# A change to a kernel

A Trainium2 kernel in raw Bass. Each change is traced through the code before it is run; then its result is given, and at the end why.

## The inputs

From the reference program:

~~~python
kernel_name = 'mk_adj_ffn_d2_adj_r2_84ea00'
~~~

The reference program's inputs, by name, type and shape:

~~~text
x: float32 [128, 64, 128]
adj: float32 [128, 64, 64]
L0_gnn_weight: float32 [128, 128]
L0_gnn_bias: float32 [128]
L0_ffn_Wr: float32 [128, 8]
L0_ffn_W1s: float32 [128, 512]
L0_ffn_b1s: float32 [512]
L0_ffn_W2s: float32 [512, 128]
L0_ffn_b2s: float32 [128]
L0_ffn_W1p: float32 [8, 128, 512]
L0_ffn_b1p: float32 [8, 512]
L0_ffn_W2p: float32 [8, 512, 128]
L0_ffn_b2p: float32 [8, 128]
L1_gnn_W1: float32 [5, 128, 256]
L1_gnn_b1: float32 [5, 256]
L1_gnn_W2: float32 [5, 256, 128]
L1_gnn_b2: float32 [5, 128]
L1_gnn_fusion_w: float32 [5]
L1_ffn_Wg: float32 [8, 128]
L1_ffn_bg: float32 [8]
L1_ffn_W1: float32 [8, 512, 128]
L1_ffn_b1: float32 [8, 512]
L1_ffn_W2: float32 [8, 128, 512]
L1_ffn_b2: float32 [8, 128]
~~~

## The kernel

This version passes the check below. Parts that the changes do not touch are left out, as marked.

~~~python
from contextlib import ExitStack
import numpy as np
import concourse.bass as bass
from concourse import mybir
F32 = mybir.dt.float32
F16 = mybir.dt.float16
BF16 = mybir.dt.bfloat16
I32 = mybir.dt.int32
U32 = mybir.dt.uint32
ALU = mybir.AluOpType
ACT = mybir.ActivationFunctionType
AX = mybir.AxisListType.X
ABSMAX = bass.bass_isa.ReduceOp.absmax
P = 128
D = 128
NODES = 64
GRAPHS = 128
TOKENS = GRAPHS * NODES
SUBS = TOKENS // P
NG = 2
GSUB = SUBS // NG
BSUB = 4
GBLK = GSUB // BSUB
EXPERTS = 8
HID = 512
CH = HID // P
TS = 256
TSUB = TS // P
TILES = -(-(2 * GSUB * P // TS + EXPERTS - 1) // 4) * 4
STILES = GSUB * P // TS
GROWS = TILES * TS
# ... lines 32 to 36 left out
QB = 4
QR = QB * LIVE
GQ = GRAPHS // NG // QB
QH = GQ // 2
GHID = 256
NE = [EXPERTS + 1, EXPERTS]
WP = 2 * HID
def pieces(layer):
    n = NE[layer] * HID
    return [(k, o, min(WP, n - o)) for k in range(2) for o in range(0, n, WP)]
def need(eng, sem, value):
    if not isinstance(value, int) or value > 0:
        eng.wait_ge(sem, value)
def loop(eng, n, unroll, step, head=False, tail=False):
    lo = unroll if head else 0
    hi = n - unroll if tail else n
    for i in range(lo):
        step(i, i)
    if hi > lo:
        with eng.Fori(lo // unroll, hi // unroll) as q:
            for j in range(unroll):
                step(q * unroll + j, j)
    for i in range(max(hi, lo), n):
        step(i, i % unroll)
# ... lines 61 to 64 left out
def build(nc, ctx, t, out):
    def sb(name, shape, dt=F32):
        return ctx.enter_context(nc.sbuf_tensor("sb_" + name, shape, dt))
    def sem(name):
        return ctx.enter_context(nc.semaphore(name))
    sorted_rows = [nc.dram_tensor(f"sorted_rows{g}", (GROWS, 2 * D), F16, kind="Internal").ap() for g in range(NG)]
    expert_rows = [nc.dram_tensor(f"expert_rows{g}", (GROWS, D), F32, kind="Internal").ap() for g in range(NG)]
    ident = sb("ident", [P, P])
    ident16 = sb("ident16", [P, P], F16)
# ... lines 74 to 77 left out
    tileno = sb("tileno", [1, TILES])
    ones_row = sb("ones_row", [1, P])
    zeros = sb("zeros", [P, 512], F16)
    X = sb("X", [P, SUBS, D])
    R = sb("R", [P, SUBS, 2 * D], F16)
    W1h = sb("W1h", [P, NE[0] * HID], F16)
# ... lines 84 to 91 stand in the diff
    Rh = sb("Rh", [P, 2, EXPERTS], F16)
    Rl = sb("Rl", [P, 2, EXPERTS], F16)
    gate_bias = sb("gate_bias", [P, EXPERTS])
    big = sb("big", [P, 2, 4])
    pw = sb("pw", [P, 2, 4])
    sc = sb("sc", [P, 2, 4])
# ... lines 98 to 113 left out
    RT = [sb(f"RT{b}", [P, 2, BSUB * P], F16) for b in range(2)]
# ... lines 115 to 129 left out
    POS = [sb(f"POS{g}", [P, 2 * GSUB], U32) for g in range(NG)]
    PW = [sb(f"PW{g}", [P, 2, GSUB]) for g in range(NG)]
    expd = sb("expd", [P, GSUB])
    den = sb("den", [P, GSUB])
    tcmp = sb("tcmp", [1, TILES, EXPERTS])
    texp = sb("texp", [1, TILES])
    EXP = [sb(f"EXP{g}", [1, TILES], I32) for g in range(NG)]
    XR = [sb(f"XR{b}", [P, TSUB, 2 * D], F16) for b in range(4)]
    BB = [sb(f"BB{b}", [P, CH + D]) for b in range(4)]
    BBs = sb("BBs", [P, CH + D])
# ... lines 140 to 147 stand in the diff
    gW2 = sb("gW2", [P, NGRP, 2, D])
    gb1 = sb("gb1", [P, NGRP, 2])
# ... lines 150 to 157 left out
    qst = sb("qst", [P, GQ, 8])
    qv = sb("qv", [P, GQ, NGRP + 1])
    qp = sb("qp", [P, GQ, NGRP + 1])
    deg = sb("deg", [P, GQ, NGRP])
    isz = sb("isz", [P, GQ, NGRP])
    dinv = sb("dinv", [P, GQ, NGRP])
    xqn = [sb(f"xqn{b}", [P, D]) for b in range(2)]
    qaT = sb("qaT", [P, NGRP, QR])
    s2 = sb("s2", [P, NGRP, D])
    qt2 = sb("qt2", [P, NGRP, D])
# ... lines 168 to 174 stand in the diff
          for x in [xs[b][:].rearrange("p s d -> p (s d)") for b in range(2)]
          + [RT[b][:].rearrange("p h t -> p (h t)").bitcast(F32) for b in range(2)]]
    h1T = aT2[:].rearrange("p b n -> p (b n)")[:, 0:2 * NGRP * QR].rearrange("p (c g n) -> p c g n", c=2, g=NGRP)
    qt = xn2[:].rearrange("p b s d -> p (b s) d")[:, 0:NGRP, :]
    bk = [ctx.enter_context(nc.psum_tensor(f"bank{k}", [P, 512], F32)) for k in range(8)]
    ld_small = sem("small_loaded")
    ld_w = [sem(f"weights_loaded{k}") for k in range(2)]
    s_const = sem("constants_made")
    s_vconst = sem("vector_constants_made")
    s_zero = sem("sorted_rows_zeroed")
    s_rmax = sem("router_reduced")
    s_rall = sem("router_max_everywhere")
    s_rscale = sem("router_scaled")
    s_fusx = sem("fusion_exp")
    s_prep = sem("prep_reduced")
    s_prepall = sem("prep_max_everywhere")
    s_scale = sem("weights_scales_ready")
    s_whi = sem("weights_hi_ready")
    s_wfree = sem("weights_piece_used")
    ld_b1 = sem("hidden_biases_loaded")
# ... lines 195 to 212 left out
    s_rank = sem("ranks_ready")
    s_diff = sem("logit_difference")
# ... lines 215 to 221 stand in the diff
    s_act = sem("hidden_activated")
    s_hh = sem("hidden_hi")
    s_hl = sem("hidden_split")
    s_yp = sem("expert_out_ready")
# ... lines 226 to 251 left out
    s_half = sem("half_combined")
    block = ctx.enter_context(nc.Block())
# ... lines 254 to 260 stand in the diff
        return [p for p in PHASES[:PHASES.index(phase)] if p[0] in kinds]
    def t0(phase):
        return sum(STILES if p[0] == "S" else TILES for p in before("SE", phase))
    def r0(phase):
        return len(before("E", phase)) * TILES // 4
    def c0(layer, g):
        return (layer * NG + g) * GSUB
    def q0(g):
# ... lines 269 to 274 stand in the diff
        sp.dma_start(rstage[:, 0, :], t["wr0"]).then_inc(ld_small, 16)
        sp.dma_start(rstage[:, 1, :], t["wr1"]).then_inc(ld_small, 16)
# ... lines 277 to 279 left out
        sp.dma_start(gate_bias[:], t["bg"].broadcast_to([P, EXPERTS])).then_inc(ld_small, 16)
        sp.dma_start(fw[:], t["fusion"].broadcast_to([P, NGRP])).then_inc(ld_small, 16)
        sp.dma_start(gb2[:].rearrange("p g d -> p (g d)"), t["gb2"].broadcast_to([P, NGRP * D])).then_inc(ld_small, 16)
        sp.dma_start(gb1[:], t["gb1"]).then_inc(ld_small, 16)
        sp.dma_start(BBs[:], t["bb0"][EXPERTS]).then_inc(ld_small, 16)
# ... lines 285 to 288 left out
        def load_block(g):
            def step(i, j):
                b = j % 2
                blk = g * GBLK + i
                need(sp, s_at, a0(0, g) + i - 1)
                for h in range(2):
                    hs = slice(h * NODES, (h + 1) * NODES)
                    sp.dma_start(AB[b][hs, :, hs],
                                 t["adjT2"][bass.ds(blk * BSUB, BSUB), hs, :].rearrange("s m n -> m s n")
                                 ).then_inc(ld_a[b], 16)
                sp.dma_start(X[:, bass.ds(blk * BSUB, BSUB), :],
# ... lines 300 to 319 stand in the diff
                         ).then_inc(s_out, 16)
        def routed(phase):
            _, layer, g = phase
            base, ride = t0(phase), rides.get(phase)
            bb = t["bb0"] if layer == 0 else t["bb1"]
            def load_rows(i, j):
                need(sp, s_tt, base + i - 3)
                sp.dma_start(XR[j][:], sorted_rows[g][bass.ds(i * TS, TS), :].rearrange("(s p) d -> p s d", p=P)
                             ).then_inc(s_xr[j], 16)
# ... lines 329 to 335 stand in the diff
                             ytmp[j][:]).then_inc(s_st[j], 16)
            def step(i, j):
                if not isinstance(i, int) or i + 4 < TILES:
                    load_rows(i + 4, j)
                store(i, j)
                if not isinstance(i, int) or i + 4 < TILES:
                    load_biases(i + 4, j)
            sp.wait_ge(s_route, layer * NG + g + 1)
            sp.wait_ge(s_scat[g], 16 * 2 * GSUB * (layer + 1))
# ... lines 345 to 352 stand in the diff
                    if ride and ride[0] == 1:
                        store_sub(*ride, (q - 1) * 4 + j)
            for i in range(TILES - 4, TILES):
                step(i, i % 4)
        def store_group(layer, g):
            loop(sp, GSUB, 4, lambda i, j: store_sub(layer, g, i))
        def quad_rows(g, half, k):
            rows = slice(k % 2 * NODES, k % 2 * NODES + LIVE)
            sub = g * GSUB + half * QH * 2 + k // 2
            return X[rows, sub:sub + 2 * QH - 1:2, :], xq[k * LIVE:(k + 1) * LIVE, half * QH:(half + 1) * QH, :]
        def quads(g):
            sp.wait_ge(s_comb, c0(0, g) + GSUB)
            if g == 0:
                sp.wait_ge(s_hl, 2 * t0(("Q", 1, 0)))
                for b in range(2):
                    sp.wait_ge(s_st[b], 16 * len(before("E", ("Q", 1, 0))) * TILES // 4)
            for half in range(2):
# ... lines 370 to 374 left out
                r = (g * GQ + half * QH) * QR
# ... lines 376 to 381 stand in the diff
                    sp.dma_start(rows, quad).then_inc(s_qst[half], 16)
            for half in range(2):
                sp.wait_ge(s_qst[half], 16 * QB * (g + 1))
# ... lines 385 to 393 stand in the diff
                quads(g)
            elif kind == "C":
                store_group(layer, g)
        sp.wait_ge(s_out, 16 * SUBS)
    @block.gpsimd
# ... lines 399 to 405 stand in the diff
        nc.gpsimd.memset(ones_row[:], 1.0)
        nc.gpsimd.memset(neghalf[:], -0.5)
        nc.gpsimd.iota(rankkey[:], pattern=[[-1, EXPERTS]], base=EXPERTS, channel_multiplier=0,
# ... lines 409 to 420 stand in the diff
        def rstds(layer, g):
# ... lines 422 to 424 left out
            def step(i, j, last=False):
                n = a0(layer, g) + i
                root(1, n, j % 2)
                if layer == 0 and not last:
                    root(0, n + 2, j % 2)
# ... lines 430 to 432 left out
            loop(pool, GBLK - 2, 2, step)
            for i in range(GBLK - 2, GBLK):
# ... lines 435 to 451 stand in the diff
        def gather(layer, g, s):
            need(pool, s_comb, c0(layer, g) + s - 3)
            for k in range(2):
                c = k * GSUB + s
                nc.gpsimd.indirect_dma_start(G[s % 4][:, k, :], None, expert_rows[g],
                                             bass.IndirectOffsetOnAxis(ap=POS[g][:, c:c + 1], axis=0)
                                             ).then_inc(s_g[s % 4], 16)
        def roots(g, half):
            qs = slice(half * QH, (half + 1) * QH)
# ... lines 461 to 463 left out
        for phase in PHASES:
            kind, layer, g = phase
# ... lines 466 to 473 stand in the diff
            elif kind == "Q":
# ... lines 475 to 488 left out
            elif kind == "E" and phase in rides:
# ... lines 490 to 495 stand in the diff
                    gather(layer, g, s)
    @block.scalar
    def _(act):
# ... lines 499 to 501 left out
        def blocks(layer, g):
            def aggregated(i, b):
                n = a0(layer, g) + i
                act.wait_ge(s_at, n + 1)
                need(act, s_conv, n - 1)
                nc.scalar.activation(aT[b][:], bk[2 + b][:], ACT.Copy).then_inc(s_atc, 1)
            def step(i, j, last=False):
                b = j % 2
                n = a0(layer, g) + i
                act.wait_ge(s_rt, n + 1)
                need(act, s_log, n - 1)
                nc.scalar.activation(RT[b][:].rearrange("p h t -> p (h t)"), bk[5 + b][:].bitcast(F16), ACT.Copy
                                     ).then_inc(s_rtc, 1)
                if layer == 0 and not last:
                    aggregated(i + 2, b)
# ... lines 517 to 519 left out
            loop(act, GBLK - 2, 2, step, head=(layer, g) == (0, 0))
            for i in range(GBLK - 2, GBLK):
                step(i, i, last=True)
# ... lines 523 to 537 stand in the diff
            def step(i, j):
                b = j % 2
                n = base + i
                act.wait_ge(s_tt, n + 1)
                need(act, s_h, 2 * (n - 1))
                nc.scalar.activation(XTt[b][:].rearrange("p h t -> p (h t)"), bk[4 + b][:, 0:TS].bitcast(F16), ACT.Copy
# ... lines 544 to 550 stand in the diff
                    for c in (2 * half, 2 * half + 1):
                        a = nc.scalar.activation(h32[b][:, c, :], bk[2 * b + half][:, (c % 2) * TS:(c % 2 + 1) * TS],
                                                 ACT.Gelu if layer == 0 else ACT.Relu,
                                                 bias=bias[:, c:c + 1], scale=inv_z[:, layer:layer + 1])
                    a.then_inc(s_act, 1)
            loop(act, n_tiles, 4, step, head=base == 0)
        def quads(g):
            def aggregated(i):
                n = q0(g) + i
                act.wait_ge(s_qa, n + 1)
                need(act, s_h1, 2 * n)
                nc.scalar.activation(qaT[:], bk[1][:, 0:NGRP * QR].rearrange("p (g n) -> p g n", g=NGRP), ACT.Copy
                                     ).then_inc(s_qac, 1)
            def hidden(i):
                n = q0(g) + i
                for c in range(2):
                    act.wait_ge(s_h1, 2 * n + c + 1)
                    if c == 0:
                        need(act, s_s2, n)
# ... lines 570 to 573 left out
            def step(i, j, last=False):
                n = q0(g) + i
                if not last:
                    aggregated(i + 1)
                act.wait_ge(s_s2, n + 1)
                need(act, s_o2, n)
                nc.scalar.activation(s2[0:QR, 0:4, :], bk[4][0:QR, :].rearrange("p (g d) -> p g d", g=4), ACT.Copy)
                nc.scalar.activation(s2[0:QR, 4, :], bk[5][0:QR, 0:D], ACT.Copy).then_inc(s_s2c, 1)
                if not last:
# ... lines 583 to 591 stand in the diff
                blocks(layer, g)
            elif kind == "R":
                gate(layer, g)
            elif kind == "W":
                prep(layer)
            elif kind in "SE":
                tiles(phase)
            elif kind == "Q":
# ... lines 600 to 606 stand in the diff
            def aggregate(i, b):
                n = a0(layer, g) + i
                pe.wait_ge(s_xn, n + 1)
                need(pe, s_atc, n - 1)
# ... lines 611 to 613 left out
            def convolve(i, b):
                n = a0(layer, g) + i
                need(pe, s_x1, n - 1)
# ... lines 617 to 623 left out
            def step(i, j, last=False):
                b = j % 2
                n = a0(layer, g) + i
                pe.wait_ge(s_rows, n + 1)
                need(pe, s_rtc, n - 1)
                bank = bk[5 + b][:].bitcast(F16)
                for h in range(2):
                    for s in range(BSUB):
                        o = (h * BSUB + s) * P
                        row = R[:, bass.ds((g * GBLK + i) * BSUB + s, 1), h * D:(h + 1) * D].rearrange("p a d -> p (a d)")
                        m = pe.transpose(bank[:, o:o + P], row, ident16[:])
                m.then_inc(s_rt, 1)
                if layer == 0 and not last:
                    aggregate(i + 2, b)
                pe.wait_ge(s_rtc, n + 1)
                for s in range(BSUB):
                    o = bk[7][:, bass.ds((i * BSUB + s) * EXPERTS, EXPERTS)]
                    terms = [(0, Rh), (1, Rh), (0, Rl), (1, Rl)]
                    for k, (h, w) in enumerate(terms):
                        m = pe.matmul(o, RT[b][:, h, s * P:(s + 1) * P], w[:, layer, :], start=k == 0, stop=k == 3)
                m.then_inc(s_log, 1)
                if layer == 0 and not last:
                    convolve(i + 2, b)
# ... lines 647 to 650 left out
            loop(pe, GBLK - 2, 2, step, head=(layer, g) == (0, 0))
            for i in range(GBLK - 2, GBLK):
                step(i, i, last=True)
        def gate(layer, g):
            c = layer * NG + g
# ... lines 656 to 665 left out
        def tiles(phase):
            kind, layer, g = phase
# ... lines 668 to 674 stand in the diff
                need(pe, s_ttc, base + i - 1)
                bank = bk[4 + b][:, 0:TS].bitcast(F16)
                for h in range(2):
                    for s in range(TSUB):
                        o = (h * TSUB + s) * P
                        if shared:
                            row = R[:, bass.ds(g * GSUB + i * TSUB + s, 1), h * D:(h + 1) * D].rearrange("p a d -> p (a d)")
# ... lines 682 to 685 left out
            def hidden(i, j, e):
# ... lines 687 to 689 left out
                for half in range(2):
                    need(pe, s_act, 2 * (n - 2) + half + 1)
                    for c in (2 * half, 2 * half + 1):
                        o = bk[2 * b + half][:, (c % 2) * TS:(c % 2 + 1) * TS]
                        for k, (w, h) in enumerate(((W1h, 0), (W1h, 1), (W1l, 0))):
                            m = pe.matmul(o, w[:, at(e, c)], XTt[b][:, h, :], start=k == 0, stop=k == 2)
                    m.then_inc(s_h, 1)
            def outs(i, j, e):
# ... lines 698 to 708 left out
                m.then_inc(s_yp, 1)
# ... lines 710 to 738 left out
        def quads(g):
# ... lines 740 to 782 left out
            def step(i, j):
                if not isinstance(i, int) or i + 1 < GQ:
                    aggregate(i + 1, j + 1)
                if not isinstance(i, int) or i + 2 < GQ:
                    turn(i + 2, j + 2)
                if not isinstance(i, int) or i >= 0:
                    support(i, j)
                if not isinstance(i, int) or i + 1 < GQ:
                    hidden(i + 1, j + 1)
                if not isinstance(i, int) or i >= 0:
                    outs(i, j)
            turn(0, 0)
            step(-1, -1)
            loop(pe, GQ - 4, 4, step, head=g == 0)
            for i in range(GQ - 4, GQ):
                step(i, i)
        left = None
        for phase in PHASES:
# ... lines 801 to 803 left out
            if kind == "A":
                blocks(layer, g)
# ... lines 806 to 814 stand in the diff
                if g == 0:
                    pe.wait_ge(ld_g, 32)
                quads(g)
                left = s_o2r, q0(g) + GQ
    @block.vector
    def _(dve):
# ... lines 821 to 838 left out
        for l in range(2):
            m = nc.vector.tensor_reduce(big[:, l, 3:4], rstage[:, l, :], AX, ALU.max, apply_absolute_value=True)
# ... lines 841 to 843 left out
        nc.vector.tensor_scalar(fwt[:, 1:2], fwt[:, 0:1], -1.0, None, ALU.mult).then_inc(s_vconst, 1)
# ... lines 845 to 864 left out
        def blocks(layer, g):
# ... lines 866 to 870 left out
            def moments(m, i, b, scale):
# ... lines 872 to 879 left out
                nc.vector.tensor_scalar(ve[m][b][:], mv[m][b][:, :, 1], EPS, scale, ALU.add, ALU.mult).then_inc(s_var[m], 1)
# ... lines 881 to 899 left out
            def split(i, b):
# ... lines 901 to 907 left out
                hi = R[:, bass.ds((g * GBLK + i) * BSUB, BSUB), 0:D]
                nc.vector.tensor_copy(hi, xs[b][:]).then_inc(s_vh, 1)
# ... lines 910 to 912 left out
            if layer == 0:
# ... lines 914 to 918 left out
                def step(i, j):
                    b = j % 2
                    ks.at(i)
                    sum_moments(i, b)
                    input_moments(i + 2, b)
                    split(i, b)
                    normalise(i + 2, b)
# ... lines 926 to 932 left out
            else:
# ... lines 934 to 937 left out
                def step(i, j):
                    ks.at(i + 1)
                    sum_moments(i + 1, (j + 1) % 2)
                    split(i, j % 2)
# ... lines 942 to 946 left out
        def gate(layer, g):
            c = layer * NG + g
            J = 2 * GSUB
            dve.wait_ge(s_log, a0(layer, g) + GBLK)
            nc.vector.tensor_scalar(lg[:].rearrange("p s e -> p (s e)"), bk[7][:, 0:GSUB * EXPERTS], inv_l[:, layer:layer + 1],
                                    None, ALU.mult).then_inc(s_lgr, 1)
# ... lines 953 to 971 left out
            nc.vector.tensor_tensor(den[:], top[:, 1, :], top[:, 0, :], ALU.subtract).then_inc(s_diff, 1)
            dve.wait_ge(s_tot, c + 1)
            own(nc.vector.tensor_copy(tot[:], bk[0][0:J, 0:EXPERTS]))
            nc.vector.tensor_tensor(totm[:], tot[:].unsqueeze(1).broadcast_to([J, J, EXPERTS]),
                                    upper[0:J, 0:J].unsqueeze(2).broadcast_to([J, J, EXPERTS]), ALU.mult).then_inc(s_totm, 1)
# ... lines 977 to 979 left out
            nc.vector.tensor_tensor(PW[g][:, 1, :], PW[g][:, 0, :], expd[:], ALU.mult)
            dve.wait_ge(s_rank, c + 1)
            own(nc.vector.tensor_scalar(cnt[:], bk[2][:, 0:EXPERTS], float(TS - 1), None, ALU.add))
            own(nc.vector.tensor_copy(cnti[:], cnt[:]))
            own(nc.vector.tensor_scalar(cnti[:], cnti[:], TS.bit_length() - 1, None, ALU.logical_shift_right))
# ... lines 985 to 991 left out
            own(nc.vector.tensor_tensor(start[:], prev[:], ntile[:], ALU.subtract))
            own(nc.vector.tensor_scalar(start[:], start[:], float(TS), None, ALU.mult))
            own(nc.vector.tensor_tensor(selw[:], bk[1][:, 0:J * EXPERTS].rearrange("p (j e) -> p j e", e=EXPERTS),
                                        start[:].unsqueeze(1).broadcast_to([P, J, EXPERTS]), ALU.add))
            own(nc.vector.tensor_tensor(selw[:], selw[:], sel[:].rearrange("p k s e -> p (k s) e"), ALU.mult))
            own(nc.vector.tensor_reduce(posf[:], selw[:], AX, ALU.add))
            nc.vector.tensor_copy(POS[g][:], posf[:])
            own(nc.vector.tensor_tensor(tcmp[:], tileno[:].unsqueeze(2).broadcast_to([1, TILES, EXPERTS]),
                                        prev[0:1].unsqueeze(1).broadcast_to([1, TILES, EXPERTS]), ALU.is_ge))
# ... lines 1001 to 1022 stand in the diff
            scales(layer, slice(0, 3))
# ... lines 1024 to 1035 stand in the diff
            nc.vector.scalar_tensor_tensor(out=row, in0=G[b][:, 0, :], scalar=PW[g][:, 0, bass.ds(i, 1)], in1=row,
                                           op0=ALU.mult, op1=ALU.add).then_inc(s_half, 1)
            dve.wait_ge(s_half, c0(layer, g) + i + 1)
            nc.vector.scalar_tensor_tensor(out=row, in0=G[b][:, 1, :], scalar=PW[g][:, 1, bass.ds(i, 1)], in1=row,
                                           op0=ALU.mult, op1=ALU.add).then_inc(s_comb, 1)
        def tiles(phase):
            kind, layer, g = phase
            base, shared, n_tiles = t0(phase), kind == "S", STILES if kind == "S" else TILES
            ride = rides.get(phase)
# ... lines 1045 to 1056 stand in the diff
            def scale_out(i, j):
                b = j % 2
                n = base + i
                dve.wait_ge(s_yp, n + 1)
                y = ytmp[j]
                bias = BBs if shared else BB[j]
                if not shared:
                    need(dve, s_st[j], 16 * r0(phase) + (i - j) * 4)
                elif base:
                    dve.wait_ge(s_st[j], 16 * len(before("E", phase)) * TILES // 4)
                nc.vector.scalar_tensor_tensor(out=y[:], in0=bk[6 + b][:, 0:TSUB * D].rearrange("p (s d) -> p s d", s=TSUB),
                                               scalar=inv_y[:, layer:layer + 1],
                                               in1=bias[:, CH:].unsqueeze(1).broadcast_to([P, TSUB, D]),
                                               op0=ALU.mult, op1=ALU.add).then_inc(s_y, 1)
                if shared:
                    rows = X[:, bass.ds(g * GSUB + i * TSUB, TSUB), :]
                    dve.wait_ge(s_y, n + 1)
                    nc.vector.tensor_tensor(rows, rows, y[:], ALU.add).then_inc(s_xsh, 1)
            split(0, 0)
# ... lines 1076 to 1081 stand in the diff
                    scale_out(q * 4 + j, j)
                    if ride:
# ... lines 1084 to 1088 left out
        def quads(phase):
            g, ride = phase[2], rides.get(phase)
            ks = InLoop(2)
            def prepare(half):
                qs = slice(half * QH, (half + 1) * QH)
                amh = am[0:QR, qs, 0:NGRP * LIVE].rearrange("p q (g m) -> p q g m", g=NGRP)
# ... lines 1095 to 1097 left out
                own(nc.vector.tensor_tensor(Aq[half][0:QR], Aq[half][0:QR],
                                            self25[0:QR].unsqueeze(1).broadcast_to([QR, QH, LIVE]), ALU.add))
                for q in range(half * QH, (half + 1) * QH):
                    m = nc.vector.bn_aggr(qst[0:QR, q, 6:8], qst[0:QR, q, 0:6])
                for k in range(NGRP):
                    m = nc.vector.tensor_tensor(amh[:, :, k, :], Aq[half][0:QR],
                                                indc[0:QR, k, :].unsqueeze(1).broadcast_to([QR, QH, LIVE]), ALU.mult)
                own(m)
                own(nc.vector.tensor_reduce(deg[0:QR, qs], amh, AX, ALU.add))
# ... lines 1107 to 1116 left out
            def rows(i, j):
# ... lines 1118 to 1120 left out
                nc.vector.tensor_scalar(xqn[b][0:QR], one(xq, i), one(qst, i)[:, 6:7], one(qp, i)[:, NGRP:NGRP + 1],
                                        ALU.subtract, ALU.mult).then_inc(s_qn, 1)
# ... lines 1123 to 1127 left out
            def columns(i, j):
                n = q0(g) + i
                dve.wait_ge(s_nt, n + 1)
                need(dve, s_o2, n - 3)
                nc.vector.tensor_tensor(NT[j % 4][0:QR], bk[0][0:QR, 0:NGRP * QR].rearrange("p (g n) -> p g n", g=NGRP),
                                        one(dinv, i).unsqueeze(2).broadcast_to([QR, NGRP, QR]), ALU.mult
                                        ).then_inc(s_ntc, 1)
            def back(i):
# ... lines 1136 to 1142 left out
                ks.mark(nc.vector.scalar_tensor_tensor(out=qt2[0:QR], in0=qt[0:QR], scalar=0.0,
                                                       in1=wind[0:QR].unsqueeze(2).broadcast_to([QR, NGRP, D]),
                                                       op0=ALU.max, op1=ALU.mult))
                ks.wait()
                ks.mark(nc.vector.tensor_reduce(qsum[0:QR], qt2[0:QR].rearrange("p g d -> p d g"), AX, ALU.add))
                ks.wait()
                nc.vector.tensor_tensor(one(xq, i), one(xq, i), qsum[0:QR], ALU.add).then_inc(s_xo, 1)
            def step(i, j):
                if not isinstance(i, int) or i >= 1:
                    back(i - 1)
                if not isinstance(i, int) or i + 2 < GQ:
                    columns(i + 2, j + 2)
                if not isinstance(i, int) or i + 3 < GQ:
                    rows(i + 3, j + 3)
# ... lines 1157 to 1162 stand in the diff
            rows(1, 1)
            columns(0, 0)
            rows(2, 2)
# ... lines 1166 to 1171 stand in the diff
            ks.base += count[0] - seen
            with dve.Fori(1, GQ // 4 - 1) as q:
                for j in range(4):
# ... lines 1175 to 1180 stand in the diff
            kind, layer, g = phase
            if kind == "A":
                blocks(layer, g)
# ... lines 1184 to 1190 stand in the diff
                tiles(phase)
            elif kind == "Q":
                quads(phase)
            elif kind == "C":
                loop(dve, GSUB, 4, lambda i, j: combine_sub(layer, g, i, j))
def kernel(**inputs):
# ... lines 1197 to 1201 left out
    def biases(b1, b2):
        n = b1.shape[0]
        return c(np.concatenate([b1.reshape(n, CH, P).transpose(0, 2, 1),
                                 np.broadcast_to(b2[:, None, :], (n, P, D))], axis=2))
    def chunks(w):
        return c(w.reshape(w.shape[0], CH, P, D).transpose(2, 0, 1, 3))
    member = np.zeros((NGRP, LIVE), np.float32)
    for k, nodes in enumerate(GRPS):
# ... lines 1210 to 1245 left out
~~~

## The check

Each version is built for the chip and then run in the instruction-level simulator with its race detector on. The run must end, and the outputs must be finite and agree with the reference within bounds. A version can fail by a data race, a semaphore race, a deadlock, NaN or inf, wrong values, a read of memory that it has not written, or a refusal by the build. The simulator fills memory that was never written with NaN and refuses most reads of bytes that still belong to an earlier tile. The race detector takes semaphore waits and drains, with what follows from them, as order. Queue order serves between TensorE's matmuls and transposes, except in the row-tile case below; on another engine it does not order a compute instruction's write after an earlier compute instruction's read, whatever the distance. It also counts as data races, when nothing orders them, two engines on one PSUM bank and 32-partition quadrant, reads included; two matmuls from different row tiles of one tiling mode into one bank and quadrant; and two Pool instructions in which different Q7 cores both read or both write the same 16 partitions, the cores being counted from each operand's start partition. A wait on an engine's compute instruction covers its earlier compute instructions. Most reads of SBUF or PSUM bytes last written under another tensor's name are refused, padding included.

## Change 1, to the kernel above

~~~diff
--- before.py
+++ after.py
@@ -84,8 +84,11 @@
     W1l = sb("W1l", [P, NE[0] * HID], F16)
     W2h = sb("W2h", [P, NE[0] * HID], F16)
     W2l = sb("W2l", [P, NE[0] * HID], F16)
-    wstage2 = sb("wstage", [P, 2, WP])
-    wstage = [wstage2[:, k, :] for k in range(2)]
+    wstage = [sb(f"wstage{k}", [P, WP]) for k in range(2)]
+    parked = ([w[:] for w in wstage]
+              + [x[:, k * WP:(k + 1) * WP] for x in (X[:, GSUB:].rearrange("p s d -> p (s d)"),
+                                                     R[:, GSUB:].rearrange("p s d -> p (s d)").bitcast(F32))
+                 for k in range(GSUB * D // WP)])
     wmax = sb("wmax", [P, 16])
     b1all = sb("b1all", [P, NE[0], CH])
     rstage = sb("rstage", [P, 2, EXPERTS])
@@ -140,8 +143,9 @@
     XTt = [sb(f"XTt{b}", [P, 2, TS], F16) for b in range(2)]
     h32all = sb("h32", [P, 2, CH, TS])
     h32 = [h32all[:, b] for b in range(2)]
-    hh = [sb(f"hh{b}", [P, CH, TS], F16) for b in range(2)]
-    hl = [sb(f"hl{b}", [P, CH, TS], F16) for b in range(2)]
+    halves = sb("halves", [P, 2, 2, CH, TS], F16)
+    hh = [halves[:, 0, b] for b in range(2)]
+    hl = [halves[:, 1, b] for b in range(2)]
     ytmp = [sb(f"ytmp{b}", [P, TSUB, D]) for b in range(4)]
     G = [sb(f"G{b}", [P, 2, D]) for b in range(4)]
     gW1 = sb("gW1", [P, NGRP, GHID])
@@ -168,7 +172,7 @@
     qsum = sb("qsum", [P, D])
     xq = h32all[:].rearrange("p b c t -> p (b c t)").rearrange("p (q d) -> p q d", d=D)
     Aq = [ytmp[b][:].rearrange("p s d -> p (s d)")[:, 0:QH * LIVE].rearrange("p (q m) -> p q m", q=QH) for b in range(2)]
-    am = wstage2[:].rearrange("p b n -> p (b n)").rearrange("p (q n) -> p q n", q=GQ)
+    am = halves[:].rearrange("p h b c t -> p (h b c t)").bitcast(F32).rearrange("p (q n) -> p q n", q=GQ)
     nb = [AB[b][:].rearrange("p s m -> p (s m)")[:, 0:NGRP * QR].rearrange("p (g b m) -> p g b m", g=NGRP, b=QB)
           for b in range(2)]
     NT = [x[:, 0:NGRP * QR].rearrange("p (g n) -> p g n", g=NGRP)
@@ -215,7 +219,8 @@
     s_exp = sem("gate_exp")
     s_route = sem("routes_ready")
     s_scat = [sem(f"rows_scattered{g}") for g in range(NG)]
-    s_xr = [sem(f"tile_loaded{b}") for b in range(4)]
+    s_xr = [sem(f"tile_rows_loaded{b}") for b in range(4)]
+    s_bb = [sem(f"tile_biases_loaded{b}") for b in range(4)]
     s_tt = sem("tile_transposed")
     s_ttc = sem("tileT_copied")
     s_h = sem("hidden_ready")
@@ -254,7 +259,7 @@
     def a0(layer, g):
         return (layer * NG + g) * GBLK
     PHASES = [("A", 0, 0), ("M", 0, 0), ("R", 0, 0), ("W", 0, 0), ("S", 0, 0), ("A", 0, 1), ("R", 0, 1), ("E", 0, 0),
-              ("S", 0, 1), ("E", 0, 1), ("M", 1, 0), ("W", 1, 0), ("Q", 1, 0), ("A", 1, 0), ("R", 1, 0), ("Q", 1, 1),
+              ("S", 0, 1), ("E", 0, 1), ("W", 1, 0), ("Q", 1, 0), ("A", 1, 0), ("R", 1, 0), ("Q", 1, 1),
               ("A", 1, 1), ("R", 1, 1), ("E", 1, 0), ("E", 1, 1), ("C", 1, 1)]
     rides = {("E", 0, 1): (0, 0), ("Q", 1, 0): (0, 1), ("E", 1, 1): (1, 0)}
     def before(kinds, phase):
@@ -269,6 +274,11 @@
         return g * GQ
     def piece0(layer, again):
         return layer * 2 * len(pieces(0)) + again * len(pieces(layer))
+    def piece(layer, p):
+        if layer == 0:
+            n = len(pieces(0))
+            return parked[p % n], (ld_w[p % n * 2 // n], 16 * (n // 2))
+        return wstage[p % 2][:], (ld_w[p % 2], 16 * (len(pieces(0)) // 2 + (p - piece0(1, 0)) // 2 + 1))
     NSMALL = 12 + 2 * 2
     @block.sync
     def _(sp):
@@ -300,20 +310,36 @@
                              t["x"][bass.ds(blk * (BSUB * P), BSUB * P), :].rearrange("(s p) d -> p s d", p=P)
                              ).then_inc(ld_a[b], 16)
             return step
-        sp.wait_ge(s_const, 1)
-        loop(sp, GBLK, 2, load_block(0), head=True)
+        def zero_rows(g, i):
+            n = GROWS // GBLK
+            sp.dma_start(sorted_rows[g][bass.ds(i * n, n), :].rearrange("(p k j) d -> p k (j d)", p=P, j=2),
+                         zeros[:].unsqueeze(1).broadcast_to([P, n // (2 * P), 512])).then_inc(s_zero, 16)
+        def load_and_zero(g):
+            load = load_block(g)
+            def step(i, j):
+                load(i, j)
+                zero_rows(g, i)
+            return step
+        sp.wait_ge(s_const, 2)
+        for i in range(2):
+            load_block(0)(i, i)
+        sp.dma_start(b1all[:], t["bb0"].rearrange("e p n -> p e n")[:, :, 0:CH]).then_inc(ld_b1, 16)
+        for p, (k, o, n) in enumerate(pieces(0)):
+            place, (loaded, _) = piece(0, p)
+            sp.dma_start(place[:, 0:n], t[f"w{k + 1}_0"][:, o:o + n]).then_inc(loaded, 16)
+        for i in range(2):
+            zero_rows(0, i)
+        with sp.Fori(1, GBLK // 2) as q:
+            for j in range(2):
+                load_and_zero(0)(q * 2 + j, j)
         sp.dma_start(gW1[:], t["gW1"]).then_inc(ld_g, 16)
         sp.dma_start(gW2[:], t["gW2"]).then_inc(ld_g, 16)
-        zr = P * 2
-        for g in range(NG):
-            for r in range(0, GROWS, zr):
-                sp.dma_start(sorted_rows[g][r:r + zr, :].rearrange("(p k) d -> p (k d)", p=P), zeros[:]).then_inc(s_zero, 16)
-        def load_weights(layer):
-            sp.dma_start(b1all[:, 0:NE[layer]], t[f"bb{layer}"].rearrange("e p n -> p e n")[:, :, 0:CH]).then_inc(ld_b1, 16)
-            for r, (k, o, n) in enumerate(2 * pieces(layer)):
-                r += layer * 2 * len(pieces(0))
-                need(sp, s_wfree, r - 1)
-                sp.dma_start(wstage[r % 2][:, 0:n], t[f"w{k + 1}_{layer}"][:, o:o + n]).then_inc(ld_w[r % 2], 16)
+        def load_piece(r):
+            p = piece0(1, 0) + r
+            k, o, n = (2 * pieces(1))[r]
+            place, (loaded, _) = piece(1, p)
+            sp.wait_ge(s_wfree, p - 1)
+            sp.dma_start(place[:, 0:n], t[f"w{k + 1}_1"][:, o:o + n]).then_inc(loaded, 16)
         def store_sub(layer, g, i):
             sp.wait_ge(s_comb, c0(layer, g) + i + 1)
             sp.dma_start(out[bass.ds((g * GSUB + i) * P, P), :], X[:, bass.ds(g * GSUB + i, 1), :].rearrange("p a d -> p (a d)")
@@ -329,7 +355,7 @@
             def load_biases(i, j):
                 e = sp.value_load(EXP[g][0:1, bass.ds(i, 1)], min_val=0, max_val=EXPERTS - 1)
                 need(sp, s_y, base + i - 3)
-                sp.dma_start(BB[j][:], bb[bass.ds(e, 1)].rearrange("a p n -> p (a n)")).then_inc(s_xr[j], 16)
+                sp.dma_start(BB[j][:], bb[bass.ds(e, 1)].rearrange("a p n -> p (a n)")).then_inc(s_bb[j], 16)
             def store(i, j):
                 sp.wait_ge(s_y, base + i + 1)
                 sp.dma_start(expert_rows[g][bass.ds(i * TS, TS), :].rearrange("(s p) d -> p s d", p=P),
@@ -345,8 +371,16 @@
             for i in range(4):
                 load_rows(i, i)
                 load_biases(i, i)
+            if phase == ("E", 0, NG - 1):
+                sp.dma_start(b1all[:, 0:NE[1]], t["bb1"].rearrange("e p n -> p e n")[:, :, 0:CH]).then_inc(ld_b1, 16)
+                load_piece(0)
+                load_piece(1)
             for i in range(4):
                 step(i, i)
+                if phase == ("E", 0, NG - 1):
+                    for r in (2 * i + 2, 2 * i + 3):
+                        if r < len(pieces(1)):
+                            load_piece(r)
             with sp.Fori(1, TILES // 4 - 1) as q:
                 for j in range(4):
                     step(q * 4 + j, j)
@@ -376,6 +410,10 @@
                 sp.dma_start(Aq[half][0:QR], t["adj25"][r:r + QH * QR, :].rearrange("(q r) m -> r q m", r=QR)
                              ).then_inc(ld_q[half], 16)
             for half in range(2):
+                if g == 0:
+                    n = len(pieces(1)) // 2
+                    for r in range(n):
+                        load_piece((2 + half) * n + r)
                 sp.wait_ge(s_xo, q0(g) + (half + 1) * QH)
                 for k in range(QB):
                     rows, quad = quad_rows(g, half, k)
@@ -385,9 +423,8 @@
         for phase in PHASES[1:]:
             kind, layer, g = phase
             if kind == "A" and layer == 0:
-                loop(sp, GBLK, 2, load_block(g))
-            elif kind == "M":
-                load_weights(layer)
+                sp.wait_ge(s_wfree, piece0(1, 0))
+                loop(sp, GBLK, 2, load_and_zero(g))
             elif kind == "E":
                 routed(phase)
             elif kind == "Q":
@@ -399,7 +436,7 @@
     def _(pool):
         nc.gpsimd.memset(AB[0][:], 0.0)
         nc.gpsimd.memset(AB[1][:], 0.0).then_inc(s_const, 1)
-        nc.gpsimd.memset(zeros[:], 0.0)
+        nc.gpsimd.memset(zeros[:], 0.0).then_inc(s_const, 1)
         nc.gpsimd.memset(ident[:], 0.0)
         nc.gpsimd.memset(upper[:], 0.0)
         nc.gpsimd.memset(ones16[:], 1.0)
@@ -409,12 +446,12 @@
                        allow_small_or_imprecise_dtypes=True)
         nc.gpsimd.iota(tileno[:], pattern=[[1, TILES]], base=0, channel_multiplier=0,
                        allow_small_or_imprecise_dtypes=True).then_inc(s_const, 1)
-        pool.wait_ge(s_const, 2)
+        pool.wait_ge(s_const, 3)
         nc.gpsimd.affine_select(out=ident[:], in_=ident[:], compare_op=ALU.not_equal, fill=1.0, base=0,
                                 pattern=[[-1, P]], channel_multiplier=1)
         nc.gpsimd.affine_select(out=upper[:], in_=upper[:], compare_op=ALU.is_ge, fill=1.0, base=0,
                                 pattern=[[-1, P]], channel_multiplier=1).then_inc(s_const, 1)
-        pool.wait_ge(s_const, 3)
+        pool.wait_ge(s_const, 4)
         nc.gpsimd.tensor_copy(ident16[:], ident[:]).then_inc(s_const, 1)
         pool.wait_ge(s_rmax, 1)
         nc.gpsimd.partition_all_reduce(big[:, :, 3], big[:, :, 3], P, ABSMAX).then_inc(s_rall, 1)
@@ -435,17 +472,20 @@
                 step(i, i, last=True)
         def scatter_ready(layer, g):
             pool.wait_ge(s_route, layer * NG + g + 1)
-            if layer == 0 and g == 0:
-                pool.wait_ge(s_zero, 16 * (NG * GROWS // (P * 2)))
+            if layer == 0:
+                pool.wait_ge(s_zero, 16 * GBLK * (g + 1))
             if layer == 1:
                 for b in range(4):
-                    pool.wait_ge(s_xr[b], 32 * (r0(("E", 0, g)) + TILES // 4))
+                    pool.wait_ge(s_xr[b], 16 * (r0(("E", 0, g)) + TILES // 4))
         def scatter(g, subs):
             for s in subs:
                 for k in range(2):
                     c = k * GSUB + s
                     nc.gpsimd.indirect_dma_start(sorted_rows[g], bass.IndirectOffsetOnAxis(ap=POS[g][:, c:c + 1], axis=0),
                                                  R[:, g * GSUB + s, :], None).then_inc(s_scat[g], 16)
+        def everywhere(layer):
+            pool.wait_ge(s_prep, layer + 1)
+            nc.gpsimd.partition_all_reduce(big[:, layer, 0:3], big[:, layer, 0:3], P, ABSMAX).then_inc(s_prepall, 1)
         def all_stored(layer, g):
             for b in range(4):
                 pool.wait_ge(s_st[b], 16 * (r0(("E", layer, g)) + TILES // 4))
@@ -466,8 +506,7 @@
             if kind == "A":
                 rstds(layer, g)
             elif kind == "M":
-                pool.wait_ge(s_prep, layer + 1)
-                nc.gpsimd.partition_all_reduce(big[:, layer, 0:3], big[:, layer, 0:3], P, ABSMAX).then_inc(s_prepall, 1)
+                everywhere(0)
             elif kind == "R" and (layer, g) != (1, 0):
                 scatter_ready(layer, g)
                 scatter(g, range(GSUB))
@@ -490,6 +529,8 @@
                 all_stored(*rides[phase])
                 for s in range(GSUB):
                     gather(*rides[phase], s)
+                    if s == 3 and layer == 0:
+                        everywhere(1)
             elif kind == "C":
                 all_stored(layer, g)
                 for s in range(GSUB):
@@ -523,15 +564,19 @@
         def gate(layer, g):
             act.wait_ge(s_diff, layer * NG + g + 1)
             nc.scalar.activation(expd[:], den[:], ACT.Exp).then_inc(s_exp, 1)
+        def hi_half(layer, r):
+            k, o, n = pieces(layer)[r]
+            place, loaded = piece(layer, piece0(layer, 1) + r)
+            act.wait_ge(*loaded)
+            nc.scalar.activation((W1h, W2h)[k][:, o:o + n], place[:, 0:n], ACT.Copy, scale=sc[:, layer, k:k + 1]
+                                 ).then_inc(s_whi, 1)
         def prep(layer):
             act.wait_ge(s_scale, layer + 1)
-            if layer == 1:
+            if layer == 0:
+                for r in range(len(pieces(0))):
+                    hi_half(0, r)
+            else:
                 act.wait_ge(s_yp, t0(("E", 1, 0)))
-            for r, (k, o, n) in enumerate(pieces(layer)):
-                p = piece0(layer, 1) + r
-                act.wait_ge(ld_w[p % 2], 16 * (p // 2 + 1))
-                nc.scalar.activation((W1h, W2h)[k][:, o:o + n], wstage[p % 2][:, 0:n], ACT.Copy, scale=sc[:, layer, k:k + 1]
-                                     ).then_inc(s_whi, 1)
         def tiles(phase):
             kind, layer, g = phase
             base, shared, n_tiles = t0(phase), kind == "S", STILES if kind == "S" else TILES
@@ -544,7 +589,7 @@
                                      ).then_inc(s_ttc, 1)
                 bias = BBs if shared else BB[j]
                 if not shared:
-                    act.wait_ge(s_xr[j], 32 * (r0(phase) + 1) + (i - j) * 8)
+                    act.wait_ge(s_bb[j], 16 * (r0(phase) + 1) + (i - j) * 4)
                 for half in range(2):
                     act.wait_ge(s_h, 2 * n + half + 1)
                     need(act, s_hl, 2 * (n - 2) + half + 1)
@@ -583,9 +628,17 @@
                     hidden(i + 1)
             aggregated(0)
             hidden(0)
-            loop(act, GQ - 4, 4, step, head=g == 0)
+            for i in range(4):
+                step(i, i)
+                if g == 0:
+                    hi_half(1, i)
+            with act.Fori(1, GQ // 4 - 1) as q:
+                for j in range(4):
+                    step(q * 4 + j, j)
             for i in range(GQ - 4, GQ):
                 step(i, i, last=i == GQ - 1)
+                if g == 0:
+                    hi_half(1, i - GQ + 8)
         for phase in PHASES:
             kind, layer, g = phase
             if kind == "A":
@@ -600,7 +653,7 @@
                 quads(g)
     @block.tensor
     def _(pe):
-        pe.wait_ge(s_const, 4)
+        pe.wait_ge(s_const, 5)
         pe.wait_ge(ld_small, 16 * NSMALL)
         pe.wait_ge(s_rscale, 1)
         def blocks(layer, g):
@@ -668,7 +721,7 @@
             base, shared, n_tiles = t0(phase), kind == "S", STILES if kind == "S" else TILES
             def wait_loaded(i, j):
                 if not shared:
-                    pe.wait_ge(s_xr[j], 32 * (r0(phase) + 1) + (i - j) * 8)
+                    pe.wait_ge(s_xr[j % 4], 16 * (r0(phase) + 1) + (i - j % 4) * 4)
             def turn(i, j):
                 b = j % 2
                 wait_loaded(i, j)
@@ -806,9 +859,11 @@
             elif kind == "R":
                 gate(layer, g)
                 left = s_route, layer * NG + g + 1
-            elif kind == "W":
-                pe.wait_ge(s_wfree, piece0(layer, 2))
+            elif kind == "W" and layer == 0:
+                pe.wait_ge(s_wfree, piece0(1, 0))
             elif kind in "SE":
+                if phase == ("E", 1, 0):
+                    pe.wait_ge(s_wfree, piece0(1, 1) + len(pieces(1)))
                 tiles(phase)
                 left = s_y, t0(phase) + (STILES if kind == "S" else TILES)
             elif kind == "Q":
@@ -1001,22 +1056,28 @@
             own(nc.vector.tensor_reduce(texp[:], tcmp[:], AX, ALU.add))
             own(nc.vector.tensor_scalar(texp[:], texp[:], float(EXPERTS - 1), None, ALU.min))
             nc.vector.tensor_copy(EXP[g][:], texp[:]).then_inc(s_route, 1)
-        def magnitudes(layer):
-            ps = pieces(layer)
-            for r, (k, o, n) in enumerate(ps):
-                p = piece0(layer, 0) + r
-                dve.wait_ge(ld_w[p % 2], 16 * (p // 2 + 1))
-                nc.vector.tensor_reduce(wmax[:, r:r + 1], wstage[p % 2][:, 0:n], AX, ALU.max, apply_absolute_value=True
-                                        ).then_inc(s_wfree, 1)
+        def magnitude(layer, r):
+            k, o, n = pieces(layer)[r]
+            place, loaded = piece(layer, piece0(layer, 0) + r)
+            dve.wait_ge(*loaded)
+            nc.vector.tensor_reduce(wmax[:, r:r + 1], place[:, 0:n], AX, ALU.max, apply_absolute_value=True
+                                    ).then_inc(s_wfree, 1)
+        def magnitudes_all(layer):
+            half = len(pieces(layer)) // 2
             dve.wait_ge(s_wfree, piece0(layer, 1))
-            half = len(ps) // 2
             for k in range(2):
                 nc.vector.tensor_reduce(big[:, layer, k:k + 1], wmax[:, k * half:(k + 1) * half], AX, ALU.max)
             dve.wait_ge(ld_b1, 16 * (layer + 1))
             nc.vector.tensor_reduce(big[:, layer, 2:3], b1all[:, 0:NE[layer]].rearrange("p e c -> p (e c)"), AX, ALU.max,
                                     apply_absolute_value=True).then_inc(s_prep, 1)
+        def lo_half(layer, r):
+            k, o, n = pieces(layer)[r]
+            place, _ = piece(layer, piece0(layer, 1) + r)
+            hi, lo = ((W1h, W1l), (W2h, W2l))[k]
+            dve.wait_ge(s_whi, layer * len(pieces(0)) + r + 1)
+            nc.vector.scalar_tensor_tensor(out=lo[:, o:o + n], in0=place[:, 0:n], scalar=sc[:, layer, k:k + 1],
+                                           in1=hi[:, o:o + n], op0=ALU.mult, op1=ALU.subtract).then_inc(s_wfree, 1)
         def prep(layer):
-            ps = pieces(layer)
             dve.wait_ge(s_prepall, layer + 1)
             own(nc.vector.scalar_tensor_tensor(out=big[:, layer, 2:3], in0=big[:, layer, 0:1], scalar=float(D),
                                                in1=big[:, layer, 2:3], op0=ALU.mult, op1=ALU.add))
@@ -1024,12 +1085,9 @@
             nc.vector.tensor_scalar(inv_z[:, layer:layer + 1], inv[:, layer, 0:1], 2.0 ** -XSCALE_LOG, None, ALU.mult)
             nc.vector.tensor_tensor(inv_y[:, layer:layer + 1], inv[:, layer, 1:2], inv[:, layer, 2:3], ALU.mult
                                     ).then_inc(s_scale, 1)
-            for r, (k, o, n) in enumerate(ps):
-                p = piece0(layer, 1) + r
-                hi, lo = ((W1h, W1l), (W2h, W2l))[k]
-                dve.wait_ge(s_whi, layer * len(pieces(0)) + r + 1)
-                nc.vector.scalar_tensor_tensor(out=lo[:, o:o + n], in0=wstage[p % 2][:, 0:n], scalar=sc[:, layer, k:k + 1],
-                                               in1=hi[:, o:o + n], op0=ALU.mult, op1=ALU.subtract).then_inc(s_wfree, 1)
+            if layer == 0:
+                for r in range(len(pieces(0))):
+                    lo_half(0, r)
         def combine_sub(layer, g, i, b):
             dve.wait_ge(s_g[b], 32 * (c0(layer, g) // 4 + 1) + (i - b) * 8)
             row = X[:, bass.ds(g * GSUB + i, 1), :].rearrange("p a d -> p (a d)")
@@ -1045,12 +1103,13 @@
             def split(i, j):
                 b = j % 2
                 n = base + i
-                for half in range(2):
-                    cs = slice(2 * half, 2 * half + 2)
+                halves = [slice(0, CH // 2), slice(CH // 2, CH)]
+                for half, cs in enumerate(halves):
                     dve.wait_ge(s_act, 2 * n + half + 1)
                     if half == 0:
                         need(dve, s_yp, n - 1)
                     nc.vector.tensor_scalar(hh[b][:, cs], h32[b][:, cs], sc[:, layer, 2:3], None, ALU.mult).then_inc(s_hh, 1)
+                for half, cs in enumerate(halves):
                     dve.wait_ge(s_hh, 2 * n + half + 1)
                     nc.vector.scalar_tensor_tensor(out=hl[b][:, cs], in0=h32[b][:, cs], scalar=sc[:, layer, 2:3],
                                                    in1=hh[b][:, cs], op0=ALU.mult, op1=ALU.subtract).then_inc(s_hl, 1)
@@ -1076,6 +1135,11 @@
             for j in range(4):
                 split(j + 1, (j + 1) % 4)
                 scale_out(j, j)
+                if phase == ("E", 0, NG - 1):
+                    for r in (2 * j, 2 * j + 1):
+                        magnitude(1, r)
+            if phase == ("E", 0, NG - 1):
+                magnitudes_all(1)
             with dve.Fori(1, n_tiles // 4 - 1) as q:
                 for j in range(4):
                     split(q * 4 + j + 1, (j + 1) % 4)
@@ -1157,6 +1221,8 @@
                 if ride:
                     for k in range(2):
                         combine_sub(*ride, i * 2 + k, (j * 2 + k) % 4)
+            if g == 0:
+                dve.wait_ge(s_yp, t0(("E", 1, 0)))
             prepare(0)
             ks.base = count[0]
             rows(0, 0)
@@ -1166,6 +1232,8 @@
             columns(1, 1)
             for i in range(4):
                 step(i, i)
+                if g == 0:
+                    lo_half(1, i)
             count[0] += 2 * 3
             seen = count[0]
             prepare(1)
@@ -1175,6 +1243,8 @@
                     step(q * 4 + j, j)
             for i in range(GQ - 4, GQ):
                 step(i, i)
+                if g == 0:
+                    lo_half(1, i - GQ + 8)
             back(GQ - 1)
             count[0] = ks.base + 2 * GQ
         for phase in PHASES:
@@ -1184,7 +1254,9 @@
             elif kind == "R":
                 gate(layer, g)
             elif kind == "M":
-                magnitudes(layer)
+                for r in range(len(pieces(0))):
+                    magnitude(0, r)
+                magnitudes_all(0)
             elif kind == "W":
                 prep(layer)
             elif kind in "SE":
~~~

### Trace

1. Hunks, in order.
 - `wstage` becomes two tensors. `parked` adds slices of `X[:, GSUB:]` and `R[:, GSUB:]`.
 - `hh`/`hl` become views of `halves`, and `am` moves from the staging buffer to `halves`.
 - `s_xr` is split into `s_xr` (rows) and `s_bb` (biases).
 - ("M",1,0) leaves PHASES, and `piece` is added.
 - SP start: wait on `s_const` 2, two blocks, `b1all`, ten parked pieces, then `zero_rows` interleaved with loads. `load_piece` serves layer 1.
 - `routed`: biases on `s_bb`; pieces 0 to 7 of layer 1 in E(0,1).
 - SP quads load pieces 8 to 15. A(0,1) waits for `s_wfree` 20 and zeroes group 1.
 - Pool: one more `s_const` increment, `s_zero` waits per group, `s_xr` in 16s, `everywhere(1)` after gather 3.
 - ACT: `hi_half`, `s_bb`, and layer 1 halves inside Q(1,0).
 - PE: `s_const` 5, `s_xr` in 16s, and `s_wfree` 36 before E(1,0).
 - DVE: `magnitude`, `magnitudes_all`, `lo_half`, reordered `split`, and a `s_yp` wait before `prepare(0)`.

2. Sizes. GSUB=32, GBLK=8, TILES=40, GROWS=10240, GQ=16. `pieces(0)` has 5+5=10 entries and `pieces(1)` has 8. `parked` is 2 + 4096/1024 from X + 4096/1024 from the F32 view of R = 10. `am` needs 16*128=2048 floats; `halves` holds 4096 fp16 values per partition, also 2048 floats. The SBUF total barely changes.

3. Parked pieces. Pieces 0 to 4 raise `ld_w[0]` and 5 to 9 raise `ld_w[1]`; each wait asks for 80, the full sum, so partial completions cannot satisfy it. Are X and R of group 1 overwritten early? Their loads follow `sp.wait_ge(s_wfree, piece0(1, 0))`, 20, which comes after all ten `lo_half` reads, themselves after `s_whi`. DVE's own later writes to R follow `ld_a` waits on those loads. The names stay X and R, and these waits order the parking.

4. Layer 1 pieces, p=20..35, on `wstage[p % 2]`. Load p waits for `s_wfree >= p-1`, so piece p-2 is used. p=20 gives `ld_w[0]` 96, p=22 gives 112, p=34 gives 16*(5+7+1)=208. Each increment follows the wait on its predecessor. In E(0,1), p=22 needs 21, raised after `scale_out(0)`. SP reaches that load after `store(0)`, which needs only the same tile's `s_y`. Magnitudes 2 and 3 come after `scale_out(1)`. No cycle appears.

5. Q(1,0). p=28 and 29 need 27 and 28, available after eight magnitudes. p=30 needs `lo_half(1,0)` after DVE step 0, which needs `hi_half(1,0)` after ACT step 0. The printed ACT step 0 waits on PE results for trips 0 and 1, fed by the DVE prologue. p=32 and 33 need 31 and 32, given by steps 2 and 3; p=34 and 35 need 33 and 34, given in steps 12 and 13, after SP passes `s_xo` 8. SP then waits for 16. The printed chain ends. Interior PE waits are left out.

6. `am` over `halves`. Before Q(1,0), DVE waits for `s_yp` 16+40+16+40=112, so the PE reads of `hh` and `hl` are over. Before E(1,0) rewrites `hh`, `columns` has waited for `s_nt` on all trips. The producer of `nb` is partly left out, but PE consumes the adjacency before `s_nt`. No printed line leaves a reader open.

7. `wmax` and `b1all`. Does `magnitude(1,0)` overwrite `wmax` while the layer 0 reduce reads it? DVE's `s_prepall` 1 wait follows Pool's wait on `s_prep`, which covers it. The `b1all` reload follows `s_wfree` 20, later than that same chain.

8. `s_bb` and `s_xr`. `load_rows(i+4)` waits for `s_tt` base+i+1, after PE's row wait for tile i. `load_biases(i+4)` waits for `s_y` base+i+1, after ACT's `s_bb` wait. Values advance by 16 per four tiles: (i-j)*4. Both keep one outstanding load per slot.

9. `zero_rows`: n=1280, k=5, shape [128,5,512] on both sides, fp16. `zeros` is ready by `s_const` 2. Group 0 gives 8*16=128, and group 1 takes the same semaphore to 256.

10. Is Pool's `s_zero >= 128` at R(0,0) met only by group 0? Group 1's first zeroing is issued in A(0,1), gated by `s_wfree` 20 and `need(sp, s_at, ...)` = 8+0-1 = 7. `s_wfree` 20 needs DVE `prep(0)`, which needs `s_prepall` 1. Pool raises that in M(0,0), ahead of `scatter_ready(0, 0)`. DVE's R(0,0) and W(0,0) show no wait on Pool's scatter, and `s_at` 7 comes from PE in A(0,0). So nothing makes SP issue `zero_rows(1, 0)` after Pool has passed its wait.

11. Trip i=1 needs `s_at` 8, still from A(0,0): also open. Trip i=2 needs `s_at` 9, from A(0,1). That requires Pool's `rstds(0, 1)`, later in Pool's program than R(0,0), so trips 2 to 7 are ordered. Two DMAs, up to 32 counts, remain unordered with the wait.

12. Could SP's queue order save it? The Trainium skill's DMA page says completion is not FIFO per issuing engine, and that two in-flight DMAs sharing a semaphore can satisfy a wait before the earlier one has landed. SP never waits on `s_zero` between groups. The removed code waited for the total of both groups, where no increment was extra. Now 128 can be composed of group 0 and group 1 counts, so `scatter(0)` could meet an unfinished zeroing of `sorted_rows[0]`.

13. Remaining places. `everywhere(1)` after gather 3 needs `s_prep` 2, raised before DVE's combining loop. Gathers 0 to 3 need no `s_comb`, so it does not block. PE's 36 is 28+8. `s_const` counts 1 to 5 agree.

14. Weighing. Most of the rework closes. The `s_zero` wait for 128 is open on printed lines to increments of group 1's trips 0 and 1. That ambiguity is in the dependency graph whatever the usual timing, and comes before any resulting data overlap. The forecast is a semaphore race.

Verdict before the run: it fails with a semaphore race (chance of passing: 14 in 100).

### Result

The version failed with a semaphore race.

~~~text
SemaphoreRace: SP (I-213) increments semaphore 105:sorted_rows_zeroed from 128 to 144 and is not ordered after Pool (I-1838)'s wait for it >= 128, which can be met by SP (I-164) (incremented it to 128) and also by this update: on hardware the wait may pass after either.
~~~

## Trying a fix

Steps 10 to 12 found it: I-213 is `zero_rows(1, 0)`, raising `s_zero` from 128 to 144, unordered with Pool's wait for 128 in `scatter_ready(0, 0)`. SP must see all group 0 zeroings complete before issuing group 1's; one wait suffices and adds no semaphore.

~~~diff
--- before.py
+++ after.py
@@ -425,4 +425,5 @@
             if kind == "A" and layer == 0:
                 sp.wait_ge(s_wfree, piece0(1, 0))
+                sp.wait_ge(s_zero, 16 * GBLK * g)
                 loop(sp, GBLK, 2, load_and_zero(g))
             elif kind == "E":
~~~

For `g` equal to 1 the wait is 128, exactly group 0's eight DMAs of 16. Every group 1 increment then follows the increments that Pool's wait counts, so it cannot stand in for them. SP has already issued all eight, and they depend on no later work, so no deadlock arises. No count or space total changes. The remaining risk is a second fault in the large rework, especially around `am` and the left-out Q lines. Chance of passing: 82 in 100.

The patched version passed the check.

The run confirms that the wait closes the race and that the rest of change 1 passes with it; it was not run on a chip. The patch cures the fault. It gives up an overlap: group 1's block loads, which share the branch, are held as well until group 0's zeroing DMAs complete. "SP must see all group 0 zeroings complete" is too strong, since one semaphore per group would also order the count.

## Why change 1 failed

The deciding rule concerns a wait for at least a count: an increment that it does not count is safe when ordered after the wait, or after the increments that the wait counted. Group 1's first two zeroings had neither order. Before the change Pool waited for the total of both groups, `16 * (NG * GROWS // (P * 2))` = 1280, so no further increment existed.

A chip could be harmed: the Trainium skill's DMA page states that completion is not FIFO per issuing engine and that DMAs in flight on one semaphore can fill each other's count, so the scatter could start before group 0's zeros have landed. No run of this kernel on a chip has shown such harm.

The trace in hindsight. The forecast was right, and steps 10 to 12 decided it; they hold. Step 5 left interior PE waits in left-out lines, and step 6 left the producer of `nb` partly unseen; the patched version keeps those parts unchanged and passes, which settles both doubts for the checker. The same pass covers the parked pieces and the `s_bb` split. The trace named no second fault, and none showed.

To carry over. When a wait for the total of several DMA groups on one semaphore is replaced by a wait per group, check whether every increment of a later group is ordered after the earlier group's wait or after the increments which that wait counts; if one is ordered after neither, the count can be met by either group.
